# A change to a kernel

A Trainium2 kernel in raw Bass. Each change is traced through the code before it is run; then its result is given, and at the end why.

## The inputs

The reference program's inputs, by name, type and shape:

~~~text
L0_attn_x: float32 [4, 512, 128]
L0_attn_Wq: float32 [128, 128]
L0_attn_Wk: float32 [128, 128]
L0_attn_Wv: float32 [128, 128]
L0_attn_Wo: float32 [128, 128]
L0_ffn_Wqkv: float32 [6, 128, 3072]
L0_ffn_q_scale: float32 [6, 64]
L0_ffn_k_scale: float32 [6, 64]
L0_ffn_Wo: float32 [6, 1024, 128]
L0_ffn_ln_g: float32 [6, 128]
L0_ffn_ln_b: float32 [6, 128]
L0_ffn_W1: float32 [6, 128, 682]
L0_ffn_b1: float32 [6, 682]
L0_ffn_W2: float32 [6, 341, 128]
L0_ffn_b2: float32 [6, 128]
~~~

## The kernel

This version passes the check below. Parts that the changes do not touch are left out, as marked.

~~~python
import numpy as np
import concourse.bass as bass
from concourse import mybir
from contextlib import ExitStack
F32 = mybir.dt.float32
F16 = mybir.dt.float16
BF16 = mybir.dt.bfloat16
ALU = mybir.AluOpType
ACT = mybir.ActivationFunctionType
AX = mybir.AxisListType
P = 128
DIM = 128
BATCHES, SEQ = 4, 512
TOKENS = BATCHES * SEQ
DEPTH = 6
HEADS, DH, WIN = 16, 64, 32
INNER = HEADS * DH
PAIRS = HEADS // 2
TILES = SEQ // P
WPT = P // WIN
KEYS = 2 * WIN
CH = 512
# ... lines 23 to 26 left out
HID = int(DIM * 4 * 2 / 3)
FCH = [(0, 128), (128, 128), (256, HID - 256)]
LN_EPS = 1e-5
GH, GD = 16, 8
HPG = 4
GROUPS = GH // HPG
SIG_EPS = 1e-6
LAYER_TILES = BATCHES * TILES
TILE_LEAD, BATCH_LEAD, LAYER_LEAD = 4, 4, 1
TR_LEAD = 2
def tile_done(T, j=0, per=1):
    return (T + TILE_LEAD) * per + (j + 1)
def batch_done(B, j=0, per=1):
    return (B + BATCH_LEAD) * per + (j + 1)
def layer_done(L, j=0, per=1):
    return (L + LAYER_LEAD) * per + (j + 1)
def build(nc, x_in, gWq, gWk, gWv, gWo, Wqkv, q_scale, k_scale, Wo, ln_g, ln_b, W1, b1, W2, b2,
          rope_in, ident_in, mask_in, slot_in, sel_in, out):
    ctx = ExitStack()
    with ctx:
        def sb(name, shape, dt=F32):
            return ctx.enter_context(nc.sbuf_tensor(name, shape, dt))
        ident = sb("ident", [P, P])
# ... lines 50 to 68 left out
        qks = sb("qks", [P, 4, DH])
        table = sb("table", [P, TILES, 4, DH])
        in_hi = sb("in_hi", [P, WIN + SEQ], F16)
        in_lo = sb("in_lo", [P, WIN + SEQ], F16)
        raw = sb("raw", [P, 4, CH])
        sq = sb("sq", [P, 4, CH])
        n2 = sb("n2", [P, 4, HPC])
        n2f = sb("n2f", [P, 4, HPC])
# ... lines 77 to 87 stand in the diff
        rsum = sb("rsum", [P, 2, HEADS])
        pT = sb("pT", [P, PAIRS, P])
        on = sb("on", [P, PAIRS, 2, DH])
        oT = sb("oT", [P, PAIRS, SEQ])
        f_in = sb("f_in", [P, SEQ])
        xc = sb("xc", [P, SEQ])
        sqd = sb("sqd", [P, SEQ])
# ... lines 95 to 102 stand in the diff
        proj, tr, sc, ov = ps[0:2], ps[2:4], ps[4:6], ps[6:8]
        def sem(name):
            return ctx.enter_context(nc.semaphore(name))
# ... lines 106 to 122 left out
        pe_tqk = tsem("pe_tqk", 4)
        pe_s = tsem("pe_s", 2)
        pe_tp = tsem("pe_tp", 2)
        pe_pv = tsem("pe_pv", 2)
        pe_to = tsem("pe_to", 2)
        act_sq = tsem("act_sq", 4)
        act_v = tsem("act_v", 4)
        act_tr = lsem("act_tr", TR_LEAD)
# ... lines 131 to 133 left out
        dve_qkn = tsem("dve_qkn", 4)
# ... lines 135 to 140 left out
        pool_add = tsem("pool_add", 4)
# ... lines 142 to 149 left out
        act_sqd = bsem("act_sqd")
        pe_var = bsem("pe_var")
# ... lines 152 to 155 left out
        dve_xn = bsem("dve_xn")
        act_xg = bsem("act_xg")
        pe_gate = bsem("pe_gate", 3)
        pe_up = bsem("pe_up", 3)
# ... lines 160 to 169 left out
        dve_tab = lsem("dve_tab", TILES)
# ... lines 171 to 181 left out
        with nc.Block() as block:
            @block.sync
            def _(sp):
# ... lines 185 to 187 left out
                sp.dma_start(ident[:, :], ident_in).then_inc(loaded, 16)
# ... lines 189 to 209 left out
            def _(pe):
                pe.wait_ge(loaded, 160)
                for g in range(4):
                    if g >= 2:
                        pe.wait_ge(init_act, g - 1)
                    for i in range(4):
                        last = pe.transpose(tr[g % 2][:, i * P:(i + 1) * P], xtok[:, 4 * g + i, :], ident[:, :])
                    last.then_inc(init_pe, 1)
                pe.wait_ge(init_act, 3)
                for i in range(4):
                    last = pe.transpose(tr[0][:, i * P:(i + 1) * P], gw_in[:, i, :], ident[:, :])
                last.then_inc(init_pe, 1)
            @block.scalar
            def _(act):
# ... lines 224 to 228 left out
                act.activation(veps[:, 0:1], ident[:, 0:1], ACT.Copy).then_inc(init_act, 1)
# ... lines 230 to 232 left out
        def norm_block(add_half, normed):
            base = Norm.n
            Norm.n += BATCHES
            with nc.Block() as block:
                @block.vector
                def _(dve):
                    for b in range(BATCHES):
                        k = 5 * (base + b)
                        if add_half:
                            dve.scalar_tensor_tensor(resid[:, b, :], xs[:, b, :], 0.5, resid[:, b, :],
                                                     ALU.mult, ALU.add).then_inc(ln_dve, 1)
# ... lines 244 to 251 left out
                        dve.tensor_tensor(xc[:, :], resid[:, b, :], proj[0][:, :], ALU.subtract).then_inc(ln_dve, 1)
                        dve.wait_ge(ln_pe, 3 * (base + b) + 2)
                        dve.tensor_scalar(veps[:, :], proj[1][:, 0:TILES], LN_EPS, None, ALU.add).then_inc(ln_dve, 1)
# ... lines 255 to 259 left out
                        dve.tensor_tensor(xs[:, b, :], xc[:, :], proj[0][:, :], ALU.mult).then_inc(ln_dve, 1)
# ... lines 261 to 264 left out
                def _(act):
                    for b in range(BATCHES):
                        act.wait_ge(ln_dve, 5 * (base + b) + 2)
                        act.activation(sqd[:, :], xc[:, :], ACT.Square).then_inc(ln_act, 1)
                @block.gpsimd
                def _(pool):
                    for b in range(BATCHES):
                        pool.wait_ge(ln_dve, 5 * (base + b) + 3)
                        pool.tensor_tensor(rstd[:, :], veps[:, :], half_neg[:, 0:TILES], ALU.pow).then_inc(ln_pool, 1)
                @block.tensor
                def _(pe):
                    for b in range(BATCHES):
# ... lines 277 to 280 left out
                        for i in range(TILES):
                            last = pe.matmul(proj[1][:, i:i + 1], sqd[:, i * P:(i + 1) * P], mean_w[:, 0:1],
                                             start=True, stop=True)
                        last.then_inc(ln_pe, 1)
# ... lines 285 to 287 left out
        def stack(half):
            L0 = half * DEPTH
            def dma_block(sp):
                with sp.Fori(0, DEPTH) as l:
# ... lines 292 to 294 left out
                    sp.wait_ge(dve_tab, layer_done(L - 1, TILES - 1, TILES))
                    for i, src in enumerate((q_scale, k_scale)):
                        row = src[bass.ds(l, 1), :]
                        hd = DH // 2
                        sp.dma_start(qks[:, 2 * i, :], row.broadcast_to([P, DH])).then_inc(t_loaded, 16)
                        sp.dma_start(qks[:, 2 * i + 1, 0:hd], row[:, hd:DH].broadcast_to([P, hd])).then_inc(t_loaded, 16)
                        sp.dma_start(qks[:, 2 * i + 1, hd:DH], row[:, 0:hd].broadcast_to([P, hd])).then_inc(t_loaded, 16)
# ... lines 302 to 312 left out
            F_DMAS = 1 + 3 * len(FCH) + 3
            T_DMAS = 6
            def pe_program(pe):
                passed[pe] = passed_pe
                def tr_fill(n):
                    pe.wait_ge(act_tr, n + (TR_LEAD - 1))
                def tqk(T, p, cs, n):
                    for c in cs:
# ... lines 321 to 327 stand in the diff
                    pe.matmul(dst, in_hi[:, cols], wcols(w_lo), start=False, stop=False)
                    return pe.matmul(dst, in_lo[:, cols], wcols(w_hi), start=False, stop=True)
                def a_qk(T, s, c, free):
                    for sm, v in free:
                        pe.wait_ge(sm, v)
                    cols = slice(WIN + s * P, WIN + (s + 1) * P)
                    three_pass(proj[c % 2][:, :], cols, lambda w: w[:, c * CH:(c + 1) * CH]).then_inc(pe_qk, 1)
                def values(T, s, windows, free=()):
                    for sm, v in free:
                        pe.wait_ge(sm, v)
                    for j in windows:
                        if j < 2:
                            pe.wait_ge(act_sq, tile_done(T, j + 2, 4))
# ... lines 341 to 343 left out
                        for par in range(2):
                            last = three_pass(proj[j % 2][par * KEYS:(par + 1) * KEYS, :], cols,
                                              lambda w: w[:, 2 * INNER:].rearrange("p (n a d) -> p n a d", a=2, d=DH)[:, :, par, :])
                        last.then_inc(pe_v, 1)
                def scores(T, s, par, n, free):
                    p = s % 2
                    for sm, v in free:
                        pe.wait_ge(sm, v)
                    pe.wait_ge(dve_sub, tile_done(T - 1, par, 2))
                    if par == 0:
                        pe.wait_ge(act_tr, n + TR_LEAD)
# ... lines 355 to 359 left out
                    for pair in range(PAIRS):
                        for w in range(WPT):
                            last = pe.matmul(sc[par][w * WIN:(w + 1) * WIN, pair * KEYS:(pair + 1) * KEYS],
                                             qT[r, p, pair, w * WIN:(w + 1) * WIN],
                                             kT[r, p, pair, w * WIN:w * WIN + KEYS],
                                             start=False, stop=True, skip_group_check=True)
                    last.then_inc(pe_s, 1)
                def tprob(T, p, n):
                    pe.wait_ge(act_exp, tile_done(T))
                    for g in range(2):
                        tr_fill(n + g)
                        for i in range(4):
# ... lines 372 to 380 stand in the diff
                    r = slice(par * KEYS, (par + 1) * KEYS)
# ... lines 382 to 388 stand in the diff
                    pe.wait_ge(dve_on, tile_done(T, 1, 2))
                    for g in range(2):
                        tr_fill(n + g)
                        for i in range(4):
                            last = pe.transpose(tr[g][:, i * P:(i + 1) * P],
                                                on[:, 4 * g + i, :, :].rearrange("q a d -> q (a d)"), ident[:, :])
                        last.then_inc(pe_to, 1)
                def f_wo(B, free, n):
                    b, L = B
                    pe.wait_ge(wo_loaded, (L + 1) * 16)
                    for sm, v in free:
                        pe.wait_ge(sm, v)
                    pe.wait_ge(act_tr, n)
                    for c in range(PAIRS):
                        last = pe.matmul(proj[1][:, :], wo_sb[:, c, :], oT[:, c, :], start=c == 0, stop=c == PAIRS - 1)
                    last.then_inc(pe_wo, 1)
# ... lines 405 to 408 left out
                def f_var(B, T):
                    pe.wait_ge(dve_sub, tile_done(T, 1, 2))
                    pe.wait_ge(act_sqd, batch_done(B))
                    for i in range(TILES):
                        last = pe.matmul(sc[1][:, i:i + 1], sqd[:, i * P:(i + 1) * P], mean_w[:, 0:1], start=True, stop=True)
                    last.then_inc(pe_var, 1)
# ... lines 415 to 419 left out
                def f_hid(B, f, free=()):
                    o, n = FCH[f]
                    pe.wait_ge(act_xg, batch_done(B))
                    for k, (bank, done) in enumerate(((HID, pe_gate), (0, pe_up))):
                        if f:
                            pe.wait_ge(*((act_gelu, batch_done(B, f - 1, 3)), (dve_hid, batch_done(B, f - 1, 3)))[k])
                        elif free:
                            pe.wait_ge(*free[k])
                        pe.matmul(proj[k][0:n, :], w1_sb[:, bank + o:bank + o + n], xg[:, :], start=True, stop=True).then_inc(done, 1)
                def f_w2(B, T):
                    pe.wait_ge(dve_sub, tile_done(T, 0, 2))
                    pe.wait_ge(dve_hid, batch_done(B, 2, 3))
                    for f, (o, n) in enumerate(FCH):
                        last = pe.matmul(sc[0][:, :], w2_sb[0:n, f, :], hid[0:n, f, :], start=f == 0, stop=f == 2)
                    last.then_inc(pe_w2, 1)
                def step(L, new_layer, B, T, s, n, has_a, has1, has2, has3, ff, tail):
                    B, Lf = B
# ... lines 437 to 440 left out
                    if tail and s == 1:
                        free_v0 = [(act_gelu, batch_done(B - 2, 2, 3))]
                        free_v1 = [(dve_hid, batch_done(B - 2, 2, 3))]
                    if tail and s == 2:
                        free_s0 = [(dve_x2, batch_done(B - 2))]
                    if ff and s == 2:
                        free_v1 = [(dve_x1, batch_done(B - 1))]
# ... lines 448 to 456 stand in the diff
                                if s == 0 and c == 0:
                                    pe.wait_ge(dve_in, batch_done(B, 1, 2))
                                if new_layer:
                                    pe.wait_ge(dve_wlo, layer_done(L, c, 6))
# ... lines 461 to 470 stand in the diff
                    def sco1():
                        if has2:
                            scores(T - 2, (s - 2) % 4, 1, None, free_s1)
                    def val(*js):
                        for j in js:
                            if has_a:
                                if new_layer:
                                    pe.wait_ge(dve_wlo, layer_done(L, 5, 6))
                                values(T, s, (j,), (free_v0, free_v1, (), ())[j])
# ... lines 480 to 487 left out
                    tq(0, 1)
                    if ff and s == 3:
# ... lines 490 to 522 stand in the diff
                    for s in range(4):
                        n = step(L, new_layer and s == 0, (B, Lf), B * TILES + s, s, n, True,
                                 started or s >= 1, started or s >= 2, started or s >= 3, started >= 1, started >= 2)
                body(L0, L0 * BATCHES, True, 0)
                body(L0, L0 * BATCHES + 1, False, 1, L0)
                with pe.Fori(2, BATCHES) as b:
                    body(L0, b + L0 * BATCHES, False, 2, L0)
# ... lines 530 to 550 left out
            def act_program(act):
                def squares(T, c):
# ... lines 553 to 555 left out
                    act.activation(sq[:, c, :], proj[c % 2][:, :], ACT.Square).then_inc(act_sq, 1)
                def store_qk(T, s, cs):
                    p = s % 2
                    act.wait_ge(pe_s, tile_done(T - 2, 1, 2))
                    for c in cs:
                        act.wait_ge(pe_tqk, tile_done(T, c, 4))
                        src = tr[c % 2][:, :].rearrange("p (n t) -> p n t", n=4)
# ... lines 563 to 565 left out
                        dst = qT[:, p, g:g + 4, :] if c < 2 else kT[:, p, g:g + 4, WIN:WIN + P]
                        act.activation(dst, src, ACT.Copy).then_inc(act_tr, 1)
                def exps(T, p):
                    act.wait_ge(dve_sub, tile_done(T, 1, 2))
# ... lines 570 to 576 stand in the diff
                def store_out(T, B, s):
                    act.wait_ge(pe_wo, batch_done(B - 1))
                    for g in range(2):
                        act.wait_ge(pe_to, tile_done(T, g, 2))
                        act.activation(oT[:, 4 * g:4 * g + 4, s * P:(s + 1) * P],
                                       tr[g][:, :].rearrange("p (n t) -> p n t", n=4), ACT.Copy).then_inc(act_tr, 1)
                def store_prob(T):
                    act.wait_ge(pe_pv, tile_done(T - 1, 1, 2))
                    for g in range(2):
                        act.wait_ge(pe_tp, tile_done(T, g, 2))
                        act.activation(pT[:, 4 * g:4 * g + 4, :],
                                       tr[g][:, :].rearrange("p (n t) -> p n t", n=4), ACT.Copy).then_inc(act_tr, 1)
                def f_input(B, xb):
                    act.wait_ge(dve_x1, batch_done(B))
                    act.wait_ge(dve_xc, batch_done(B - 1))
                    h = DIM // 2
                    act.activation(f_in[0:h, :], xs[0:h, xb, :], ACT.Copy).then_inc(act_fin, 1)
                    act.activation(f_in[h:DIM, 1:SEQ], xs[h:DIM, xb, 0:SEQ - 1], ACT.Copy).then_inc(act_fin, 1)
# ... lines 595 to 608 stand in the diff
                def split_in(B, xb):
                    act.wait_ge(dve_x2, batch_done(B - BATCHES))
                    act.wait_ge(pe_v, tile_done(B * TILES - 1, 3, 4))
                    h = DIM // 2
                    act.activation(in_hi[0:h, WIN:], xs[0:h, xb, :], ACT.Copy).then_inc(act_in, 1)
                    act.activation(in_hi[h:DIM, WIN + 1:], xs[h:DIM, xb, 0:SEQ - 1], ACT.Copy).then_inc(act_in, 1)
                def step(T, s, has_a, has1, has2, has3, ff, tail, B, xb, Lf):
                    def sq(c):
                        if has_a:
                            squares(T, c)
                    if s:
                        sq(0)
                        sq(1)
                    if has3:
                        store_out(T - 3, B if s == 3 else B - 1, (s - 3) % 4)
# ... lines 624 to 649 stand in the diff
                        act.wait_ge(pe_v, tile_done(B * TILES - 1, 3, 4))
                        for c in range(6):
                            act.activation(w_hi[:, c * CH:(c + 1) * CH], w_stage[:, c * CH:(c + 1) * CH], ACT.Copy,
                                           scale=W_SCALE).then_inc(act_whi, 1)
                    split_in(B, xb)
                    for s in range(4):
                        step(B * TILES + s, s, True, started or s >= 1, started or s >= 2, started or s >= 3, started >= 1,
                             started >= 2, B, prev_xb, Lf)
# ... lines 658 to 666 left out
                B = (L0 + DEPTH) * BATCHES
                Te = B * TILES
                step(Te, 4, False, True, True, True, False, True, B, None, None)
                step(Te + 1, 5, False, False, True, True, False, True, B, None, None)
                store_out(Te - 1, B - 1, TILES - 1)
# ... lines 672 to 678 stand in the diff
                def rotary(T, s, c):
                    k = 0 if c < 2 else 2
                    hd = DH // 2
                    b = c % 2
                    dve.wait_ge(act_sq, tile_done(T, c, 4))
                    dve.wait_ge(pool_r, tile_done(T - 1, 2 * c, 8))
                    dve.tensor_reduce(n2[:, c, :], sq[:, c, :].rearrange("p (h d) -> p h d", d=DH),
                                      axis=AX.X, op=ALU.add).then_inc(dve_n2, 1)
                    dve.wait_ge(pool_add, tile_done(T, c - 2, 4))
                    src = raw[:, c, :].rearrange("p (h d) -> p h d", d=DH)
                    a1 = t1[:, b, :].rearrange("p (h d) -> p h d", d=DH)
                    a2 = t2[:, b, :].rearrange("p (h d) -> p h d", d=DH)
                    cos = table[:, s, k, :].unsqueeze(1).broadcast_to([P, HPC, DH])
                    sin = table[:, s, k + 1, :].unsqueeze(1).broadcast_to([P, HPC, DH])
                    dve.tensor_tensor(a1, src, cos, ALU.mult)
                    dve.tensor_tensor(a2[:, :, 0:hd], src[:, :, hd:DH], sin[:, :, 0:hd], ALU.mult)
                    dve.tensor_tensor(a2[:, :, hd:DH], src[:, :, 0:hd], sin[:, :, hd:DH], ALU.mult).then_inc(dve_rot, 1)
# ... lines 696 to 705 stand in the diff
                    dve.wait_ge(pe_tp, tile_done(T - 2, 1, 2))
                    dve.wait_ge(dve_sum, tile_done(T - 2))
                    if True:
                        src = sc[par][:, :].rearrange("q (n k) -> q n k", k=KEYS)
                        dve.wait_ge(dve_sub, tile_done(T - 1, par, 2))
                        dve.tensor_reduce(smax[:, par, :], src, axis=AX.X, op=ALU.max).then_inc(dve_max, 1)
                        dve.wait_ge(dve_max, tile_done(T, par, 2))
                        dve.tensor_tensor(prob[:, p, :, par, :], src, bc(smax[:, par, :], KEYS), ALU.subtract).then_inc(dve_sub, 1)
                def sums(T, p):
                    dve.wait_ge(act_exp, tile_done(T))
                    dve.wait_ge(dve_rs, tile_done(T - 2))
                    dve.tensor_reduce(psumr[:, p, :], prob[:, p, :, :, :].rearrange("q n a k -> q (n a) k"),
                                      axis=AX.X, op=ALU.add).then_inc(dve_sum, 1)
                    dve.wait_ge(dve_sum, tile_done(T))
                    dve.wait_ge(dve_on, tile_done(T - 2, 1, 2))
                    dve.reciprocal(rsum[:, p, :], psumr[:, p, :]).then_inc(dve_rs, 1)
                def out_norm(T, p):
                    dve.wait_ge(dve_rs, tile_done(T))
                    dve.wait_ge(pe_to, tile_done(T - 1, 1, 2))
                    for par in range(2):
                        dve.wait_ge(pe_pv, tile_done(T, par, 2))
                        dve.tensor_tensor(on[:, :, par, :], ov[par][:, :].rearrange("q (n d) -> q n d", d=DH),
                                          bc(rsum[:, p, :].rearrange("q (n a) -> q n a", a=2)[:, :, par], DH),
                                          ALU.mult).then_inc(dve_on, 1)
                def f_resid1(B, xb):
                    dve.wait_ge(pe_wo, batch_done(B))
# ... lines 732 to 738 stand in the diff
                    dve.wait_ge(pool_rstd, batch_done(B - 1))
                    dve.tensor_scalar(veps[:, :], sc[1][:, 0:TILES], LN_EPS, None, ALU.add).then_inc(dve_veps, 1)
                def f_diag(B):
                    dve.wait_ge(pool_rstd, batch_done(B))
                    dve.wait_ge(pe_rep, batch_done(B - 1))
                    dve.tensor_tensor(diag[:, :, :], ident[:, :].unsqueeze(1).broadcast_to([P, TILES, P]),
# ... lines 745 to 751 stand in the diff
                    for f in fs:
                        o, n = FCH[f]
                        dve.wait_ge(pe_up, batch_done(B, f, 3))
                        dve.wait_ge(act_gelu, batch_done(B, f, 3))
                        dve.scalar_tensor_tensor(hid[0:n, f, :], proj[1][0:n, :], b1_sb[0:n, 0, f:f + 1], gel[0:n, f % 2, :],
                                                 ALU.add, ALU.mult).then_inc(dve_hid, 1)
                def f_resid2(B, xb):
                    dve.wait_ge(pe_w2, batch_done(B))
                    dve.wait_ge(act_fin, batch_done(B, 1, 2))
                    dve.scalar_tensor_tensor(xs[:, xb, :], sc[0][:, :], vec[:, 2:3], xs[:, xb, :], ALU.add, ALU.add).then_inc(dve_x2, 1)
                def split_in(B, xb):
                    h = DIM // 2
                    dve.wait_ge(act_in, batch_done(B, 1, 2))
                    dve.tensor_tensor(in_lo[0:h, WIN:], xs[0:h, xb, :], in_hi[0:h, WIN:], ALU.subtract).then_inc(dve_in, 1)
                    dve.tensor_tensor(in_lo[h:DIM, WIN + 1:], xs[h:DIM, xb, 0:SEQ - 1], in_hi[h:DIM, WIN + 1:], ALU.subtract).then_inc(dve_in, 1)
                def step(T, s, has_a, has1, has2, ff, tail, B, xb, tail_xb):
                    def rot(c):
                        if has_a:
                            rotary(T, s, c)
                    def norm(*cs):
                        for c in cs:
                            if has_a:
                                normalise(T, s, c)
                    if s == 0 and has2:
                        shift_max(T - 2, 0, 1)
                    rot(0)
                    if s and has2:
                        shift_max(T - 2, s % 2, 1)
# ... lines 780 to 812 stand in the diff
                            dve.wait_ge(act_whi, layer_done(L, c, 6))
                            dve.scalar_tensor_tensor(w_lo[:, c * CH:(c + 1) * CH], w_stage[:, c * CH:(c + 1) * CH], W_SCALE,
                                                     w_hi[:, c * CH:(c + 1) * CH], ALU.mult, ALU.subtract).then_inc(dve_wlo, 1)
                    split_in(B, xb)
                    if new_layer:
                        dve.wait_ge(t_loaded, (L + 1) * (16 * T_DMAS))
                        dve.wait_ge(dve_rot, tile_done(B * TILES - 1, 3, 4))
                        for s in range(TILES):
                            dve.tensor_tensor(table[:, s, :, :], rope[:, s, :, :], qks[:, :, :], ALU.mult).then_inc(dve_tab, 1)
                        dve.wait_ge(dve_tab, layer_done(L, TILES - 1, TILES))
# ... lines 823 to 846 left out
            def pool_program(pool):
                passed[pool] = passed_pool
                def chunk(T, c):
# ... lines 850 to 852 left out
                    pool.tensor_scalar(n2f[:, c, :], n2[:, c, :], NORM_FLOOR, None, ALU.max).then_inc(pool_r, 1)
                    pool.wait_ge(pool_r, tile_done(T, 2 * c, 8))
# ... lines 855 to 861 stand in the diff
                    if s == 0:
                        pool.memset(kT[:, p, :, 0:WIN], 0.0).then_inc(pool_carry, 1)
                    else:
                        pool.tensor_copy(kT[:, p, :, 0:WIN], kT[:, 1 - p, :, P:P + WIN]).then_inc(pool_carry, 1)
                def f_rstd(B):
                    pool.wait_ge(dve_veps, batch_done(B))
                    pool.wait_ge(dve_diag, batch_done(B - 1))
                    pool.tensor_tensor(rstd[:, :], veps[:, :], half_neg[:, 0:TILES], ALU.pow).then_inc(pool_rstd, 1)
                def body(B, first):
                    T0 = B * TILES
                    for s in range(4):
                        T = T0 + s
# ... lines 874 to 880 stand in the diff
                        chunk(T, 3)
                        if s == 3 and not first:
                            f_rstd(B - 1)
                n_half = half * (8 * DEPTH * LAYER_TILES)
                body(L0 * BATCHES, True)
                with pool.Fori(1, DEPTH * BATCHES) as i:
                    body(i + L0 * BATCHES, False)
                f_rstd((L0 + DEPTH) * BATCHES - 1)
# ... lines 889 to 898 left out
        def global_attention():
# ... lines 900 to 912 left out
            with nc.Block() as block:
# ... lines 914 to 919 left out
                def _(pe):
                    pe.wait_ge(g_zero, 2)
                    pe.wait_ge(g_act_w, 1)
                    for b in range(BATCHES):
# ... lines 924 to 935 left out
                        for t in range(TILES):
                            last = pe.matmul(ps[6][:, t * P:(t + 1) * P], xs[:, b, t * P:(t + 1) * P], gwT[:, 2, :],
                                             start=True, stop=True)
                        last.then_inc(g_pe_v, 1)
# ... lines 940 to 942 left out
                        def score(u):
# ... lines 944 to 947 left out
                            for j in range(2):
                                i = 2 * h + j
                                r = slice(32 * i, 32 * i + 32)
                                last = pe.matmul(ps[i][:, :], k_st[r, g, t * P:(t + 1) * P], q_st[r, g, :], start=True, stop=True)
                            last.then_inc(g_pe_s, 1)
                        def apply(u):
# ... lines 954 to 958 left out
                            for j in range(2):
                                i = 2 * h + j
                                last = pe.matmul(ps[4 + g % 2][32 * i:32 * i + 32, :], vaug[:, t, HPG * g + i, :],
                                                 sig[:, n % 4, j, :], start=t == 0, stop=t == TILES - 1,
                                                 skip_group_check=True)
                            last.then_inc(g_pe_o, 1)
# ... lines 965 to 970 left out
                        for k in range(2):
                            for g in range(GROUPS):
                                last = pe.matmul(ps[6 + k][:, :], sel[:, k, g, :], og[:, g, :], start=g == 0, stop=g == GROUPS - 1)
                            last.then_inc(g_pe_nd, 1)
# ... lines 975 to 977 left out
                def _(act):
                    for k in range(2):
                        for r in range(4):
                            last = act.activation(gw_qk[:, k, :, :, r, :],
                                                  gwT[:, k, :].rearrange("p (g i d) -> p g i d", g=GROUPS, i=HPG), ACT.Copy)
                    last.then_inc(g_act_w, 1)
                    for b in range(BATCHES):
# ... lines 985 to 992 left out
                        for u in range(32):
# ... lines 994 to 998 left out
                            for j in range(2):
                                last = act.activation(sig[:, n % 4, j, :], ps[2 * h + j][:, :], ACT.Sigmoid, scale=GD ** -0.5)
# ... lines 1001 to 1034 left out
        with nc.Block() as block:
            @block.tensor
            def _(pe):
                for g in range(4):
                    if g >= 2:
                        pe.wait_ge(fin_act, g - 1)
                    for i in range(4):
                        last = pe.transpose(tr[g % 2][:, i * P:(i + 1) * P], resid[:, g, i * P:(i + 1) * P], ident[:, :])
# ... lines 1043 to 1070 left out
def window_masks():
# ... lines 1072 to 1075 left out
    first = inner.copy()
# ... lines 1077 to 1109 left out
~~~

## The check

Each version is built for the chip and then run in the instruction-level simulator with its race detector on. The run must end, and the outputs must be finite and agree with the reference within bounds. A version can fail by a data race, a semaphore race, a deadlock, NaN or inf, wrong values, a read of memory that it has not written, or a refusal by the build. The simulator fills memory that was never written with NaN and refuses most reads of bytes that still belong to an earlier tile. The race detector takes semaphore waits and drains, with what follows from them, as order. Queue order serves between TensorE's matmuls and transposes, except in the row-tile case below; on another engine it does not order a compute instruction's write after an earlier compute instruction's read, whatever the distance. It also counts as data races, when nothing orders them, two engines on one PSUM bank and 32-partition quadrant, reads included; two matmuls from different row tiles of one tiling mode into one bank and quadrant; and two Pool instructions in which different Q7 cores both read or both write the same 16 partitions, the cores being counted from each operand's start partition. A wait on an engine's compute instruction covers its earlier compute instructions. Most reads of SBUF or PSUM bytes last written under another tensor's name are refused, padding included.

## Change 1, to the kernel above

~~~diff
--- before.py
+++ after.py
@@ -77,11 +77,11 @@
         rn = sb("rn", [P, 4, HPC])
         t1 = sb("t1", [P, 2, CH])
         t2 = sb("t2", [P, 2, CH])
-        rot = sb("rot", [P, 4, CH])
-        qkn = sb("qkn", [P, 2, 4, CH])
+        rot = sb("rot", [P, 2, CH])
+        qkn = sb("qkn", [P, 1, 4, CH])
         qT = sb("qT", [P, 2, PAIRS, P])
         kT = sb("kT", [P, 2, PAIRS, WIN + P])
-        vw = sb("vw", [P, 2, WPT, CH])
+        vw = sb("vw", [P, TILES, WPT, CH])
         smax = sb("smax", [P, 2, HPC])
         prob = sb("prob", [P, 2, PAIRS, 2, KEYS])
         psumr = sb("psumr", [P, 2, HEADS])
@@ -95,8 +95,8 @@
         veps = sb("veps", [P, TILES])
         rstd = sb("rstd", [P, TILES])
         diag = sb("diag", [P, TILES, P])
-        xn = sb("xn", [P, SEQ])
-        xg = sb("xg", [P, SEQ])
+        xn = xc
+        xg = sqd
         gel = sb("gel", [P, 2, SEQ])
         hid = sb("hid", [P, 3, SEQ])
         ps = [ctx.enter_context(nc.psum_tensor(f"ps{i}", [P, 512], F32)) for i in range(8)]
@@ -321,7 +321,7 @@
                         tr_fill(n + c)
                         pe.wait_ge(dve_qkn, tile_done(T, c, 4))
                         for i in range(4):
-                            last = pe.transpose(tr[c % 2][:, i * P:(i + 1) * P], qkn[:, p, c, i * P:(i + 1) * P], ident[:, :])
+                            last = pe.transpose(tr[c % 2][:, i * P:(i + 1) * P], qkn[:, 0, c, i * P:(i + 1) * P], ident[:, :])
                         last.then_inc(pe_tqk, 1)
                 def three_pass(dst, cols, wcols):
                     pe.matmul(dst, in_hi[:, cols], wcols(w_hi), start=True, stop=False)
@@ -372,9 +372,7 @@
                             last = pe.transpose(tr[g][:, i * P:(i + 1) * P],
                                                 prob[:, p, 4 * g + i, :, :].rearrange("q a k -> q (a k)"), ident[:, :])
                         last.then_inc(pe_tp, 1)
-                def outputs(T, p, par, n, free):
-                    for sm, v in free:
-                        pe.wait_ge(sm, v)
+                def outputs(T, v, par, n):
                     pe.wait_ge(dve_on, tile_done(T - 1, par, 2))
                     pe.wait_ge(act_tr, n + TR_LEAD)
                     wait_apart(pe, act_v, tile_done(T, WPT - 1, 4))
@@ -382,7 +380,7 @@
                     for pair in range(PAIRS):
                         for w in range(WPT):
                             last = pe.matmul(ov[par][w * WIN:(w + 1) * WIN, pair * DH:(pair + 1) * DH],
-                                             pT[r, pair, w * WIN:(w + 1) * WIN], vw[r, p, w, pair * DH:(pair + 1) * DH],
+                                             pT[r, pair, w * WIN:(w + 1) * WIN], vw[r, v, w, pair * DH:(pair + 1) * DH],
                                              start=True, stop=True, skip_group_check=True)
                     last.then_inc(pe_pv, 1)
                 def tout(T, n):
@@ -448,9 +446,8 @@
                     if ff and s == 3:
                         free_s0 = [(dve_xc, batch_done(B - 1))]
                     n_out = n + (2 if has3 else 0)
-                    n_q = n_out + (2 if has1 else 0)
-                    n_prob = n_q + (2 if has2 else 0)
-                    n_qk = n_prob + (2 if has1 else 0)
+                    n_qk = n_out + (4 if has1 else 0)
+                    n_prob = n_qk + (2 if has2 else 0)
                     def a(*cs):
                         for c in cs:
                             if has_a:
@@ -461,10 +458,10 @@
                                 a_qk(T, s, c, [(act_v, tile_done(T - 1, 2 + c, 4))] if c < 2 else [(act_sq, tile_done(T, c - 2, 4))])
                     def tq(*cs):
                         if has1:
-                            tqk(T - 1, (s - 1) % 2, cs, n_out if cs[0] == 0 else n_prob - 2)
+                            tqk(T - 1, (s - 1) % 2, cs, n_out)
                     def pv(par):
                         if has2:
-                            outputs(T - 2, s % 2, par, n_prob, ())
+                            outputs(T - 2, (s - 2) % TILES, par, n_prob)
                     def sco0():
                         if has1:
                             scores(T - 1, (s - 1) % 4, 0, n_qk, free_s0)
@@ -490,33 +487,40 @@
                         f_mean(B - 1, T - 2)
                     if tail and s in (0, 4):
                         f_rep(B - 2, T - 2)
-                    if has2:
-                        tprob(T - 2, s % 2, n_q)
+                    a(3)
                     tq(2, 3)
-                    a(3)
-                    pv(0)
+                    def tp():
+                        if has2:
+                            tprob(T - 2, s % 2, n_qk)
                     if tail and s in (1, 5):
                         f_hid(B - 2, 0, [(act_sq, tile_done(T, 2, 4)), (act_sq, tile_done(T, 3, 4))] if has_a else ())
                         sco0()
+                        tp()
                         f_hid(B - 2, 1)
+                        pv(0)
+                        f_hid(B - 2, 2)
                         pv(1)
-                        f_hid(B - 2, 2)
                         val(0, 1)
                         f_w2(B - 2, T - 1 if has1 else T - 2)
                         val(2, 3)
                     elif ff and s == 2:
+                        val(0)
                         sco0()
+                        tp()
+                        f_wo((B - 1, Lf), [(act_sq, tile_done(T, 3, 4))], n_out + TR_LEAD)
+                        pv(0)
                         pv(1)
-                        f_wo((B - 1, Lf), [(act_sq, tile_done(T, 3, 4))], n_out + TR_LEAD)
-                        val(0, 1, 2, 3)
+                        val(1, 2, 3)
                     else:
+                        val(0, 1)
                         sco0()
-                        val(0, 1)
+                        tp()
+                        val(2, 3)
                         if ff and s == 3:
                             f_var(B - 1, T - 2)
+                        pv(0)
                         pv(1)
-                        val(2, 3)
-                    return n_qk
+                    return n_prob
                 n_half = half * (8 * DEPTH * LAYER_TILES)
                 def body(L, B, new_layer, started, Lf=None):
                     n = n_half if not started else n_half + (B - L0 * BATCHES) * 32 - 14
@@ -570,7 +574,7 @@
                     v = prob[:, p, :, :, :].rearrange("q n a k -> q (n a k)")
                     act.activation(v, v, ACT.Exp).then_inc(act_exp, 1)
                 def store_v(T, p, windows):
-                    act.wait_ge(pe_pv, tile_done(T - 2, 1, 2))
+                    act.wait_ge(pe_pv, tile_done(T - TILES, 1, 2))
                     for j in windows:
                         act.wait_ge(pe_v, tile_done(T, j, 4))
                         act.activation(vw[:, p, j, :], proj[j % 2][:, :], ACT.Copy, scale=1.0 / W_SCALE).then_inc(act_v, 1)
@@ -595,14 +599,15 @@
                 def f_square(B, L):
                     act.wait_ge(f_loaded, (L + 1) * (16 * F_DMAS))
                     act.wait_ge(dve_xc, batch_done(B))
-                    act.wait_ge(pe_var, batch_done(B - 1))
+                    act.wait_ge(pe_up, batch_done(B - 1, 2, 3))
                     act.activation(sqd[:, :], xc[:, :], ACT.Square).then_inc(act_sqd, 1)
                 def f_affine(B):
                     act.wait_ge(dve_xn, batch_done(B))
-                    act.wait_ge(pe_up, batch_done(B - 1, 2, 3))
+                    act.wait_ge(pe_var, batch_done(B))
                     act.activation(xg[:, :], xn[:, :], ACT.Identity, bias=vec[:, 1:2], scale=vec[:, 0:1]).then_inc(act_xg, 1)
-                def f_gelu(B):
-                    for f, (o, n) in enumerate(FCH):
+                def f_gelu(B, *fs):
+                    for f in fs:
+                        o, n = FCH[f]
                         act.wait_ge(pe_gate, batch_done(B, f, 3))
                         act.wait_ge(dve_hid, batch_done(B, f - 2, 3))
                         act.activation(gel[0:n, f % 2, :], proj[0][0:n, :], ACT.Gelu, bias=b1_sb[0:n, 1, f:f + 1]).then_inc(act_gelu, 1)
@@ -624,26 +629,39 @@
                     if s == 0:
                         sq(0)
                         sq(1)
-                    if has2:
-                        exps(T - 2, s % 2)
                     sq(2)
                     if has1:
                         store_qk(T - 1, (s - 1) % 4, (0, 1))
-                    if has2:
-                        store_prob(T - 2)
+                    sq(3)
                     if has1:
                         store_qk(T - 1, (s - 1) % 4, (2, 3))
-                    sq(3)
+                    if tail and s in (1, 5):
+                        f_gelu(B - 2, 0)
+                    if has2:
+                        exps(T - 2, s % 2)
                     if ff and s == 3:
                         f_square(B - 1, Lf)
                     if tail and s in (0, 4):
                         f_affine(B - 2)
                     if tail and s in (1, 5):
-                        f_gelu(B - 2)
-                    if has_a:
-                        store_v(T, s % 2, (0, 1, 2, 3))
-                    if ff and s == 2:
+                        if has2:
+                            store_prob(T - 2)
+                        f_gelu(B - 2, 1)
+                        f_gelu(B - 2, 2)
+                        if has_a:
+                            store_v(T, s % 4, (0, 1, 2, 3))
+                    elif ff and s == 2:
+                        store_v(T, s % 4, (0,))
+                        store_prob(T - 2)
+                        store_v(T, s % 4, (1, 2, 3))
                         f_input(B - 1, xb)
+                    else:
+                        if has_a:
+                            store_v(T, s % 4, (0, 1))
+                        if has2:
+                            store_prob(T - 2)
+                        if has_a:
+                            store_v(T, s % 4, (2, 3))
                 def body(L, B, xb, new_layer, started, prev_xb=None, Lf=None):
                     if new_layer:
                         act.wait_ge(w_loaded, (L + 2) * 16)
@@ -672,7 +690,7 @@
                 f_input(B - 1, BATCHES - 1)
                 f_square(B - 1, L0 + DEPTH - 1)
                 f_affine(B - 1)
-                f_gelu(B - 1)
+                f_gelu(B - 1, 0, 1, 2)
             def dve_program(dve):
                 def bc(ap, n):
                     return ap.unsqueeze(2).broadcast_to([P, HPC, n])
@@ -696,10 +714,9 @@
                 def normalise(T, s, c):
                     dve.wait_ge(pool_add, tile_done(T, c, 4))
                     dve.wait_ge(pool_r, tile_done(T, 2 * c + 1, 8))
-                    if c == 0:
-                        dve.wait_ge(pe_tqk, tile_done(T - 2, 3, 4))
-                    dve.tensor_tensor(qkn[:, s % 2, c, :].rearrange("p (h d) -> p h d", d=DH),
-                                      rot[:, c, :].rearrange("p (h d) -> p h d", d=DH), bc(rn[:, c, :], DH),
+                    dve.wait_ge(pe_tqk, tile_done(T - 1, c, 4))
+                    dve.tensor_tensor(qkn[:, 0, c, :].rearrange("p (h d) -> p h d", d=DH),
+                                      rot[:, c % 2, :].rearrange("p (h d) -> p h d", d=DH), bc(rn[:, c, :], DH),
                                       ALU.mult).then_inc(dve_qkn, 1)
                 def shift_max(T, p, par):
                     dve.wait_ge(pe_s, tile_done(T, par, 2))
@@ -732,7 +749,7 @@
                     dve.tensor_tensor(xs[:, xb, :], xs[:, xb, :], proj[1][:, :], ALU.add).then_inc(dve_x1, 1)
                 def f_centre(B):
                     dve.wait_ge(pe_mean, batch_done(B))
-                    dve.wait_ge(dve_xn, batch_done(B - 1))
+                    dve.wait_ge(act_xg, batch_done(B - 1))
                     dve.tensor_tensor(xc[:, :], f_in[:, :], sc[0][:, :], ALU.subtract).then_inc(dve_xc, 1)
                 def f_veps(B):
                     dve.wait_ge(pe_var, batch_done(B))
@@ -745,7 +762,7 @@
                                       rstd[:, :].unsqueeze(2).broadcast_to([P, TILES, P]), ALU.mult).then_inc(dve_diag, 1)
                 def f_scale(B):
                     dve.wait_ge(pe_rep, batch_done(B))
-                    dve.wait_ge(act_xg, batch_done(B - 1))
+                    dve.wait_ge(act_sqd, batch_done(B))
                     dve.tensor_tensor(xn[:, :], xc[:, :], sc[0][:, :], ALU.mult).then_inc(dve_xn, 1)
                 def f_gated(B, fs):
                     dve.wait_ge(pe_w2, batch_done(B - 1))
@@ -780,33 +797,36 @@
                     if tail and s in (0, 4):
                         f_diag(B - 2)
                     rot(1)
-                    if has2:
-                        sums(T - 2, s % 2)
                     if tail and s in (2, 6):
                         f_resid2(B - 2, tail_xb)
                     if ff and s == 3:
                         f_centre(B - 1)
+                    if tail and s in (0, 4):
+                        f_scale(B - 2)
                     rot(2)
                     norm(0)
-                    if tail and s in (0, 4):
-                        f_scale(B - 2)
                     if tail and s in (1, 5):
                         f_gated(B - 2, (0,))
                     if has1:
                         shift_max(T - 1, (s - 1) % 2, 0)
                     rot(3)
+                    norm(1)
+                    if tail and s in (1, 5):
+                        f_gated(B - 2, (1,))
+                    if has2:
+                        sums(T - 2, s % 2)
+                    norm(2)
+                    if tail and s in (1, 5):
+                        f_gated(B - 2, (2,))
                     if ff and s == 3:
                         f_veps(B - 1)
-                    if tail and s in (1, 5):
-                        f_gated(B - 2, (1,))
-                    norm(1, 2)
+                    if ff and s == 2:
+                        norm(3)
+                        f_resid1(B - 1, xb)
                     if has2:
                         out_norm(T - 2, s % 2)
-                    if tail and s in (1, 5):
-                        f_gated(B - 2, (2,))
-                    norm(3)
-                    if ff and s == 2:
-                        f_resid1(B - 1, xb)
+                    if not (ff and s == 2):
+                        norm(3)
                 def body(L, B, xb, new_layer, started, prev_xb=None, tail_xb=None):
                     if new_layer:
                         for c in range(6):
@@ -855,7 +875,8 @@
                     pool.wait_ge(dve_qkn, tile_done(T - 1, c, 4))
                     pool.tensor_tensor(rn[:, c, :], n2f[:, c, :], half_neg[:, :], ALU.pow).then_inc(pool_r, 1)
                     pool.wait_ge(dve_rot, tile_done(T, c, 4))
-                    pool.tensor_tensor(rot[:, c, :], t1[:, b, :], t2[:, b, :], ALU.add).then_inc(pool_add, 1)
+                    pool.wait_ge(dve_qkn, tile_done(T, c - 2, 4))
+                    pool.tensor_tensor(rot[:, c % 2, :], t1[:, b, :], t2[:, b, :], ALU.add).then_inc(pool_add, 1)
                 def carry(T, s):
                     p = s % 2
                     wait_apart(pool, pe_s, tile_done(T - 2, 1, 2))
@@ -874,7 +895,7 @@
                         chunk(T, 0)
                         chunk(T, 1)
                         if s:
-                            fills = n_half + 4 if first and s == 1 else n_half + (B - L0 * BATCHES) * 32 + (8 * s - 6)
+                            fills = n_half + 4 if first and s == 1 else n_half + (B - L0 * BATCHES) * 32 + (8 * s - 8)
                             pool.wait_ge(act_tr, fills + TR_LEAD)
                         carry(T, s)
                         chunk(T, 2)
~~~

### Trace

1. The hunks, in order.
 - `rot` shrinks to 2 slots, `qkn` to 1, `vw` grows to 4. `xn` becomes `xc` and `xg` becomes `sqd`.
 - PE: `tqk` reads slot 0. `outputs` takes a `vw` index `v`. The `tr` counts are reordered (`n_qk`, `n_prob`). `a(3)`, `tq(2,3)`, `tp`, `pv`, `val` and `f_wo` move.
 - ACT: `store_v` waits on T-TILES. `f_square` and `f_affine` swap waits, `f_gelu` is split, and the step is reordered.
 - DVE: `normalise` waits on `pe_tqk` of T-1. `f_centre` waits on `act_xg`, `f_scale` on `act_sqd`. `sums`, `f_scale`, `f_veps`, the norms and `out_norm` move.
 - Pool: the add waits on `dve_qkn` and writes `rot[:, c % 2]`. The carry count goes from 8s-6 to 8s-8.

2. Space per partition: `rot` -4096, `qkn` -8192, `vw` +16384, `xn` and `xg` -4096. The net is 0 bytes, so the allocation total does not grow.

3. Can the Pool overwrite a `rot` slot still being read? `pool.wait_ge(dve_qkn, tile_done(T, c - 2, 4))`: for c=2 at T=5 it is 37, the value after chunk 0 of tile 5. For c=0 it is (9)*4-1 = 35, chunk 2 of tile 4, the previous slot-0 reader. At T=0, c=0 it is 15, under the lead of 16. Chunk 3 waits on chunk 1's norm. DVE runs `rot(3)` before `norm(1)`, and `rot(3)` needs only `pool_add(T,1)`, which needs the previous tile's chunk 3. `norm(2)` needs add 2, which needs `norm(0)`, already issued. No cycle, and each reuse is ordered.

4. Is one `qkn` slot safe? `pe.wait_ge(dve_qkn, tile_done(T, c, 4))` guards the read, and `dve.wait_ge(pe_tqk, tile_done(T - 1, c, 4))` guards the overwrite chunk by chunk. The transposes of T-1 run in PE step T. `norm(2)` of T needs `tq(2)`, whose `tr_fill` needs the first `store_qk` copy; ACT reaches that after `sq(2)`. `sq(3)` now precedes `store_qk(2,3)`, and PE now issues `a(3)` before `tq(2,3)`. `a(3)` needs `act_sq(T,1)` only. The line holding `a(2)` is left out; the order of the rest of the step is consistent.

5. Do the `tr` counts match the ACT copies? ACT now copies out 2, qk 4, prob 2. PE: `n_out = n + 2`, `tqk` uses `n_out + c`, `tprob` uses `n_out + 4 + g`, and it returns `n_prob`. First batch: s=0 adds 0, s=1 adds 4, s=2 adds 6, s=3 adds 8, giving 18 = 32 - 14, the body's formula. `scores` waits for `n_qk + 2`, all four qk copies; `outputs` for `n_prob + 2`, both prob copies; `f_wo` for `n_out + 2`, the out copies. All bases stay even, so bank parity agrees.

6. The Pool's lower count: the carry needs `store_qk(T-1)` complete. Batch 0: s=1 needs 4, s=2 needs 4+4 = 8 = 16-8, s=3 needs 10+2+4 = 16 = 24-8. Batch b: 32b - 14 + 8s + 6 = 32b + 8s - 8. Exact in every case.

7. `vw` slots: tile T is stored in s%4 and read two steps later at (s-2)%4: s=0 gives 2, s=1 gives 3, tail steps 4 and 5 give 2 and 3. The store waits on `pe_pv(T-4,1)`, the last reader of that slot, and PE keeps `pv(0)` before `pv(1)`. All four windows over 128 rows are written before a read, guarded by `act_v(T,3)`.

8. Does `xn = xc` race? `f_centre(B)` overwrites `xc` after `act_xg(B-1)`, ACT's last read; that wait also covers the DVE write, since `f_affine` waited on `dve_xn`. `f_scale` overwrites it after `act_sqd(B)`, ACT's square read. The removed `act_xg(B-1)` wait is held transitively by `f_centre`. In place, each element is read and written at the same address with a PSUM second input, so no two-port mode arises.

9. Does `xg = sqd` race? `f_square(B)` waits on `pe_up(B-1, 2)`, the last matmul reading `xg`; the gate matmul precedes it on PE. `f_affine(B)` waits on `pe_var(B)`, the last reader of the squares. In body B, `f_square(B-1)` at s=3 needs `f_hid(B-2,2)`, issued at s=1. In the drain it was issued at s=5. At the start, batch_done(-1,2,3) is 12, the lead. No cycle.

10. Step s=1 on three queues. PE: `f_hid 0`, `sco0`, `tp`, `f_hid 1`, `pv(0)`, `f_hid 2`, `pv(1)`, val, `f_w2`. ACT: gelu 0, exps, `store_prob`, gelu 1, gelu 2, `store_v`. DVE: gated 0, `shift_max(T-1,0)`, `rot(3)`, `norm(1)`, gated 1, sums, `norm(2)`, gated 2, `out_norm`. Gated 1 needs `f_hid 1`, which needs gelu 0, gated 0 and `tp`. `tp` needs exps, which needs `dve_sub(T-2,1)` from early in the step. Gated 2 needs `pv(0)` passed, whose `dve_on(T-3)` is a step old. It moves.

11. At tail s=5, `f_hid 0` has `free=()` and now precedes the `pv(0)` that waited on `act_v`. Could it write `proj` while ACT still reads it? It waits on `act_xg(B-2)`, issued in ACT's step 4 after the last `store_v`, and a wait on an ACT instruction covers earlier ones. Closed.

12. Step s=2: PE has `val(0)`, `sco0`, `tp`, `f_wo`, `pv`, `val(1..3)`; ACT has `store_v(0)`, `store_prob`, `store_v(1..3)`. `f_wo` writes `proj[1]` after `act_sq(T,3)`. `val(1)` waits on `dve_x1`, and DVE does `f_resid1` before `out_norm`, needing only `f_wo`. `val(0)` is on `proj[0]`. The Trainium skill says two engines may not touch one bank and quadrant together; these waits separate them.

13. Steps s=3 and s=0. `f_var` follows `val(2,3)`, and ACT has `store_v(0,1)`, `store_prob`, `store_v(2,3)`, the same order as PE. `f_veps` sits before `out_norm` and waits only on `f_var`, which precedes `pv`. Pool's `f_rstd` follows chunk 3, whose add needs `norm(1)`, already issued. `f_scale` before `rot(2)` needs `f_rep`, which needs `f_diag`, earlier on DVE; `act_sqd` is a step old.

14. The later `sums`: `shift_max(T-1,0)` writes the other `prob` slot and waits on `dve_sum(T-3)`, a step old. `exps` covers both halves through `dve_sub(T-2,1)`.

15. Nothing printed fails. The riskiest new access is ACT writing `xg` over `sqd`, closed by `act.wait_ge(pe_var, batch_done(B))`, with `pe_up` guarding the next square. The residue is in the left-out lines, among them the views of global attention and the PE drain. The forecast is a pass.

Verdict before the run: it passes the check (chance of passing: 84 in 100).

### Result

The version passed the check.

## Why change 1 passed

A near version deadlocked:

~~~text
DeadlockException: Deadlock detected!
simulate(): machine quiescent with 31 timeline(s) still parked — deadlock:
  core 0 I-22232: parked on SemWait { wait: SyncWait { sync_type: semaphore, id: 126, ant_name: Some("pe_wo"), wait_mode: sem_ge_reg, wait_value: None, wait_reg: Some("SP_tmp_317") }, receive_overhead_ns: 0 }
  core 0 I-6015: parked on SemWait { wait: SyncWait { sync_type: semaphore, id: 107, ant_name: Some("pe_pv"), wait_mode: sem_ge_imm, wait_value: Some(10), wait_reg: None }, receive_overhead_ns: 4 }
[cut]
~~~

From that version to this one (the hunks that bear on the fault; 7 others are left out):

~~~diff
--- before.py
+++ after.py
@@ -78,9 +78,9 @@
         t1 = sb("t1", [P, 2, CH])
         t2 = sb("t2", [P, 2, CH])
-        rot = sb("rot", [P, 4, CH])
-        qkn = sb("qkn", [P, 2, 4, CH])
+        rot = sb("rot", [P, 2, CH])
+        qkn = sb("qkn", [P, 1, 4, CH])
         qT = sb("qT", [P, 2, PAIRS, P])
         kT = sb("kT", [P, 2, PAIRS, WIN + P])
-        vw = sb("vw", [P, 2, WPT, CH])
+        vw = sb("vw", [P, TILES, WPT, CH])
         smax = sb("smax", [P, 2, HPC])
         prob = sb("prob", [P, 2, PAIRS, 2, KEYS])
@@ -373,7 +373,5 @@
                                                 prob[:, p, 4 * g + i, :, :].rearrange("q a k -> q (a k)"), ident[:, :])
                         last.then_inc(pe_tp, 1)
-                def outputs(T, p, par, n, free):
-                    for sm, v in free:
-                        pe.wait_ge(sm, v)
+                def outputs(T, v, par, n):
                     pe.wait_ge(dve_on, tile_done(T - 1, par, 2))
                     pe.wait_ge(act_tr, n + TR_LEAD)
@@ -383,5 +381,5 @@
                         for w in range(WPT):
                             last = pe.matmul(ov[par][w * WIN:(w + 1) * WIN, pair * DH:(pair + 1) * DH],
-                                             pT[r, pair, w * WIN:(w + 1) * WIN], vw[r, p, w, pair * DH:(pair + 1) * DH],
+                                             pT[r, pair, w * WIN:(w + 1) * WIN], vw[r, v, w, pair * DH:(pair + 1) * DH],
                                              start=True, stop=True, skip_group_check=True)
                     last.then_inc(pe_pv, 1)
@@ -464,5 +462,5 @@
                     def pv(par):
                         if has2:
-                            outputs(T - 2, s % 2, par, n_prob, ())
+                            outputs(T - 2, (s - 2) % TILES, par, n_prob)
                     def sco0():
                         if has1:
@@ -577,5 +575,5 @@
                     act.activation(v, v, ACT.Exp).then_inc(act_exp, 1)
                 def store_v(T, p, windows):
-                    act.wait_ge(pe_pv, tile_done(T - 2, 1, 2))
+                    act.wait_ge(pe_pv, tile_done(T - TILES, 1, 2))
                     for j in windows:
                         act.wait_ge(pe_v, tile_done(T, j, 4))
@@ -652,17 +650,17 @@
                         f_gelu(B - 2, 2)
                         if has_a:
-                            store_v(T, s % 2, (0, 1, 2, 3))
+                            store_v(T, s % 4, (0, 1, 2, 3))
                     elif ff and s == 2:
-                        store_v(T, s % 2, (0,))
+                        store_v(T, s % 4, (0,))
                         store_prob(T - 2)
-                        store_v(T, s % 2, (1, 2, 3))
+                        store_v(T, s % 4, (1, 2, 3))
                         f_input(B - 1, xb)
                     else:
                         if has_a:
-                            store_v(T, s % 2, (0, 1))
+                            store_v(T, s % 4, (0, 1))
                         if has2:
                             store_prob(T - 2)
                         if has_a:
-                            store_v(T, s % 2, (2, 3))
+                            store_v(T, s % 4, (2, 3))
                 def body(L, B, xb, new_layer, started, prev_xb=None, Lf=None):
                     if new_layer:
~~~

The risky edit moves value stores ahead of probability stores. In the first batch's step s=2 the else branch runs, since `ff` is false. ACT issues `store_v(T, s % 4, (0, 1))`, then `store_prob(T - 2)`. PE's `pv` needs those probability copies through `pe.wait_ge(act_tr, n + TR_LEAD)`. So `store_v` must not wait for this step's `pv(1)`.

`act.wait_ge(pe_pv, tile_done(T - TILES, 1, 2))` keeps it free: at T=2 it asks for 6, under the starting lead of 8. Four `vw` slots make the older wait sufficient, with `s % 4` writing and `(s - 2) % TILES` reading.

The near version has the same order, but two slots and `tile_done(T - 2, 1, 2)`. At T=2 that is 10, the `pe_pv` value in the message. ACT would wait for `pv(1)`, and `pv(0)` for copies behind that wait. I-6015 is likely this wait; DVE's `out_norm` for tile 0 also waits for 10. The parked `pe_wo` wait is likely a consequence.

The kernel before the change also waited on T-2 but issued `store_prob` before `store_v`; in its else branch PE issued `pv(0)` before any `val`, and `pv(1)` after `val(0, 1)` but before `val(2, 3)`. The deciding rule, a queue held by its own earlier wait, comes from the code and the message.

On a chip. No chip run of this version is shown, and a pass in the simulator leaves that open.

The trace in hindsight. The forecast was right. Step 7 named the T-4 wait as slot protection, and steps 12 and 13 compared the queues, but none tested `store_v`'s `pe_pv` wait against the later `store_prob`, the real risk.

False words:
- Step 3, "needs only `pool_add(T,1)`": `rot(3)` also waits on `act_sq(T,3)` and `pool_r(T-1,6)`.
- Step 4, "needs `act_sq(T,1)` only": in a new layer `a(3)` also waits on `dve_wlo`.
- Step 13, "waits only on `f_var`": `f_veps` also waits on `pool_rstd(B-1)`.

The 0-byte total, the 18 fills and the carry counts recount correctly. Step 4 rested partly on the left-out `a(2)` call. The pass settles step 15's doubt about left-out lines for the simulator only.

To carry over. When stores on one in-order queue are moved ahead of others, check each moved store's buffer-free wait: it must not need work that depends on a store now behind it. Where extra slots allow an older tile's wait, check write index, read index and wait distance together.
